# Thinning the TensorE waits in the expert-list pipeline (row transposes and down projections)

A Trainium2 kernel in raw Bass, reviewed for correctness before it was run.

## The reference

~~~python
import numpy as np
import jax
import jax.numpy as jnp
def _softmax(x, axis=-1):
    return jax.nn.softmax(x, axis=axis)
def _gelu(x):
    return jax.nn.gelu(x, approximate=True)
def _silu(x):
    return jax.nn.silu(x)
def _sigmoid(x):
    return jax.nn.sigmoid(x)
def _layernorm(x, axis=-1, eps=1e-05):
    m = jnp.mean(x, axis=axis, keepdims=True)
    v = jnp.var(x, axis=axis, keepdims=True)
    return (x - m) / jnp.sqrt(v + eps)
def _scatter_add(tgt, idx, src, axis=0):
    return tgt.at[idx].add(src)
def _segment_sum(src, seg, n):
    return jax.ops.segment_sum(src, seg, n)
kernel_name = 'mk_vit_tower_cls_d1_tok_img1024_r4_720e75'
def setup_inputs(seed: int=0):
    np.random.seed(seed)
    _w = jnp.asarray
    def _rec_inputs():
        import jax
        import jax.numpy as jnp
        _rk = jax.random.key(seed)
        x = -0.00016672 + 0.999947 * jax.random.normal(jax.random.fold_in(_rk, 1), (32, 3, 96, 96), jnp.float32)
        cls_tok = 0.02 * jax.random.normal(jax.random.fold_in(_rk, 5), (1, 1, 256), jnp.float32)
        return (x, cls_tok)
    x, cls_tok = _rec_inputs()
    def _L0_tok_setup():
        import jax, jax.numpy as jnp
        import numpy as np
        IMAGE_SIZE = 96
        PATCH = 16
        N_EMBD = 256
        C = 3
        N_PATCHES = (IMAGE_SIZE // PATCH) ** 2
        PATCH_DIM = C * PATCH * PATCH
        key = jax.random.key(seed)
        kx, kw, kb, kp = jax.random.split(key, 4)
        B = 64
        x = jax.random.normal(kx, (B, C, IMAGE_SIZE, IMAGE_SIZE), dtype=jnp.float32)
        bound = 1.0 / np.sqrt(PATCH_DIM)
        W = jax.random.uniform(kw, (N_EMBD, PATCH_DIM), minval=-bound, maxval=bound, dtype=jnp.float32)
        b = jax.random.uniform(kb, (N_EMBD,), minval=-bound, maxval=bound, dtype=jnp.float32)
        pos_embd = jax.random.normal(kp, (1, N_PATCHES, N_EMBD), dtype=jnp.float32) * 0.02
        return {'x': x, 'W': W, 'b': b, 'pos_embd': pos_embd}
    _L0_tok_all = _L0_tok_setup()
    _L0_tok_in = {k: v for k, v in _L0_tok_all.items() if k in ('W', 'b', 'pos_embd')}
    del _L0_tok_all
    def _L0_attn_setup():
        import jax, jax.numpy as jnp
        import numpy as np
        B, N, EMBED, HEADS = (1, 512, 256, 16)
        HD = EMBED // HEADS
        BASE = 10000.0
        EPS = 1e-05
        def _rope(t):
            d = t.shape[-1]
            n = t.shape[-2]
            inv_freq = 1.0 / BASE ** (jnp.arange(0, d, 2, dtype=jnp.float32) / d)
            pos = jnp.arange(n, dtype=jnp.float32)
            ang = pos[:, None] * inv_freq[None, :]
            cos = jnp.concatenate([jnp.cos(ang), jnp.cos(ang)], axis=-1)
            sin = jnp.concatenate([jnp.sin(ang), jnp.sin(ang)], axis=-1)
            t1, t2 = (t[..., :d // 2], t[..., d // 2:])
            rot = jnp.concatenate([-t2, t1], axis=-1)
            return t * cos + rot * sin
        key = jax.random.key(seed)
        ks = jax.random.split(key, 7)
        s = EMBED ** (-0.5)
        return {'x': jax.random.normal(ks[0], (B, N, EMBED), dtype=jnp.float32), 'Wq': jax.random.normal(ks[1], (EMBED, EMBED), dtype=jnp.float32) * s, 'Wk': jax.random.normal(ks[2], (EMBED, EMBED), dtype=jnp.float32) * s, 'Wv': jax.random.normal(ks[3], (EMBED, EMBED), dtype=jnp.float32) * s, 'Wo': jax.random.normal(ks[4], (EMBED, EMBED), dtype=jnp.float32) * s, 'Wg1': jax.random.normal(ks[5], (EMBED, HD), dtype=jnp.float32) * s, 'Wg2': jax.random.normal(ks[6], (HD, EMBED), dtype=jnp.float32) * HD ** (-0.5), 'ln_w': jnp.ones((EMBED,), dtype=jnp.float32), 'ln_b': jnp.zeros((EMBED,), dtype=jnp.float32)}
    _L0_attn_all = _L0_attn_setup()
    _L0_attn_in = {k: v for k, v in _L0_attn_all.items() if k in ('Wq', 'Wk', 'Wv', 'Wo', 'Wg1', 'Wg2', 'ln_w', 'ln_b')}
    del _L0_attn_all
    def _L0_ffn_setup():
        import jax, jax.numpy as jnp
        import numpy as np
        HIDDEN = 256
        N_EXPERTS = 32
        MOE_I = 128
        N_GROUP = 4
        TOPK_GROUP = 2
        TOP_K = 6
        N_LOCAL_GROUPS = 16
        ANCHOR_I = 64
        SHARED_I = 128
        ROUTED_SCALE = 0.2
        ANCHOR_ALPHA = 0.1
        BATCH, SEQ = (1, 256)
        def _moe_forward(hidden_states, gate_weight, gate_bias, w_gate, w_up, w_down, shared_w_gate, shared_w_up, shared_w_down, anchor_w_gate, anchor_w_up, anchor_w_down):
            B, S, H = hidden_states.shape
            x = hidden_states.reshape(-1, H)
            T = x.shape[0]
            E = gate_weight.shape[0]
            L = anchor_w_gate.shape[0]
            logits = x @ gate_weight.T
            scores = jax.nn.sigmoid(logits)
            sc = scores + gate_bias
            grp = sc.reshape(T, N_GROUP, E // N_GROUP)
            group_scores = jax.lax.top_k(grp, 2)[0].sum(-1)
            _, gidx = jax.lax.top_k(group_scores, TOPK_GROUP)
            gmask = jax.nn.one_hot(gidx, N_GROUP, dtype=sc.dtype).sum(1)
            emask = jnp.repeat(gmask, E // N_GROUP, axis=1)
            masked = jnp.where(emask > 0, sc, -jnp.inf)
            _, topidx = jax.lax.top_k(masked, TOP_K)
            tw = jnp.take_along_axis(scores, topidx, axis=-1)
            tw = tw / (tw.sum(-1, keepdims=True) + 1e-20) * ROUTED_SCALE
            g = jnp.einsum('th,ehi->tei', x, w_gate)
            u = jnp.einsum('th,ehi->tei', x, w_up)
            eo = jnp.einsum('tei,eih->teh', jax.nn.silu(g) * u, w_down)
            cw = (jax.nn.one_hot(topidx, E, dtype=x.dtype) * tw[..., None]).sum(1)
            routed = jnp.einsum('te,teh->th', cw, eo)
            shared = jax.nn.silu(x @ shared_w_gate) * (x @ shared_w_up) @ shared_w_down
            lg = topidx[:, 0] // (E // L)
            ag = jnp.einsum('th,lhi->tli', x, anchor_w_gate)
            au = jnp.einsum('th,lhi->tli', x, anchor_w_up)
            ao = jnp.einsum('tli,lih->tlh', jax.nn.silu(ag) * au, anchor_w_down)
            acw = jax.nn.one_hot(lg, L, dtype=x.dtype)
            anchor = jnp.einsum('tl,tlh->th', acw, ao)
            out = routed + shared + ANCHOR_ALPHA * anchor
            return out.reshape(B, S, H)
        key = jax.random.key(seed)
        ks = jax.random.split(key, 13)
        s = 0.02
        return {'hidden_states': jax.random.normal(ks[0], (BATCH, SEQ, HIDDEN), jnp.float32), 'gate_weight': s * jax.random.normal(ks[1], (N_EXPERTS, HIDDEN), jnp.float32), 'gate_bias': s * jax.random.normal(ks[2], (N_EXPERTS,), jnp.float32), 'w_gate': s * jax.random.normal(ks[3], (N_EXPERTS, HIDDEN, MOE_I), jnp.float32), 'w_up': s * jax.random.normal(ks[4], (N_EXPERTS, HIDDEN, MOE_I), jnp.float32), 'w_down': s * jax.random.normal(ks[5], (N_EXPERTS, MOE_I, HIDDEN), jnp.float32), 'shared_w_gate': s * jax.random.normal(ks[6], (HIDDEN, SHARED_I), jnp.float32), 'shared_w_up': s * jax.random.normal(ks[7], (HIDDEN, SHARED_I), jnp.float32), 'shared_w_down': s * jax.random.normal(ks[8], (SHARED_I, HIDDEN), jnp.float32), 'anchor_w_gate': s * jax.random.normal(ks[9], (N_LOCAL_GROUPS, HIDDEN, ANCHOR_I), jnp.float32), 'anchor_w_up': s * jax.random.normal(ks[10], (N_LOCAL_GROUPS, HIDDEN, ANCHOR_I), jnp.float32), 'anchor_w_down': s * jax.random.normal(ks[11], (N_LOCAL_GROUPS, ANCHOR_I, HIDDEN), jnp.float32)}
    _L0_ffn_all = _L0_ffn_setup()
    _L0_ffn_in = {k: v for k, v in _L0_ffn_all.items() if k in ('gate_weight', 'gate_bias', 'w_gate', 'w_up', 'w_down', 'shared_w_gate', 'shared_w_up', 'shared_w_down', 'anchor_w_gate', 'anchor_w_up', 'anchor_w_down')}
    del _L0_ffn_all
    return {'x': x, 'cls_tok': cls_tok, 'L0_tok_W': _L0_tok_in['W'], 'L0_tok_b': _L0_tok_in['b'], 'L0_tok_pos_embd': _L0_tok_in['pos_embd'], 'L0_attn_Wq': _L0_attn_in['Wq'], 'L0_attn_Wk': _L0_attn_in['Wk'], 'L0_attn_Wv': _L0_attn_in['Wv'], 'L0_attn_Wo': _L0_attn_in['Wo'], 'L0_attn_Wg1': _L0_attn_in['Wg1'], 'L0_attn_Wg2': _L0_attn_in['Wg2'], 'L0_attn_ln_w': _L0_attn_in['ln_w'], 'L0_attn_ln_b': _L0_attn_in['ln_b'], 'L0_ffn_gate_weight': _L0_ffn_in['gate_weight'], 'L0_ffn_gate_bias': _L0_ffn_in['gate_bias'], 'L0_ffn_w_gate': _L0_ffn_in['w_gate'], 'L0_ffn_w_up': _L0_ffn_in['w_up'], 'L0_ffn_w_down': _L0_ffn_in['w_down'], 'L0_ffn_shared_w_gate': _L0_ffn_in['shared_w_gate'], 'L0_ffn_shared_w_up': _L0_ffn_in['shared_w_up'], 'L0_ffn_shared_w_down': _L0_ffn_in['shared_w_down'], 'L0_ffn_anchor_w_gate': _L0_ffn_in['anchor_w_gate'], 'L0_ffn_anchor_w_up': _L0_ffn_in['anchor_w_up'], 'L0_ffn_anchor_w_down': _L0_ffn_in['anchor_w_down']}
def reference(x, cls_tok, L0_tok_W, L0_tok_b, L0_tok_pos_embd, L0_attn_Wq, L0_attn_Wk, L0_attn_Wv, L0_attn_Wo, L0_attn_Wg1, L0_attn_Wg2, L0_attn_ln_w, L0_attn_ln_b, L0_ffn_gate_weight, L0_ffn_gate_bias, L0_ffn_w_gate, L0_ffn_w_up, L0_ffn_w_down, L0_ffn_shared_w_gate, L0_ffn_shared_w_up, L0_ffn_shared_w_down, L0_ffn_anchor_w_gate, L0_ffn_anchor_w_up, L0_ffn_anchor_w_down):
    import jax
    import jax.numpy as jnp
    def _L0_tok_ref(x, W, b, pos_embd):
        import jax, jax.numpy as jnp
        import numpy as np
        IMAGE_SIZE = 96
        PATCH = 16
        N_EMBD = 256
        C = 3
        N_PATCHES = (IMAGE_SIZE // PATCH) ** 2
        PATCH_DIM = C * PATCH * PATCH
        B, Cc, H, Wd = x.shape
        p = PATCH
        Hp, Wp = (H // p, Wd // p)
        patches = x.reshape(B, Cc, Hp, p, Wp, p)
        patches = patches.transpose(0, 2, 4, 1, 3, 5)
        patches = patches.reshape(B, Hp * Wp, Cc * p * p)
        out = jnp.einsum('bnd,ed->bne', patches, W) + b + pos_embd
        return out
    def _L0_attn_ref(x, Wq, Wk, Wv, Wo, Wg1, Wg2, ln_w, ln_b):
        import jax, jax.numpy as jnp
        import numpy as np
        B, N, EMBED, HEADS = (1, 512, 256, 16)
        HD = EMBED // HEADS
        BASE = 10000.0
        EPS = 1e-05
        def _rope(t):
            d = t.shape[-1]
            n = t.shape[-2]
            inv_freq = 1.0 / BASE ** (jnp.arange(0, d, 2, dtype=jnp.float32) / d)
            pos = jnp.arange(n, dtype=jnp.float32)
            ang = pos[:, None] * inv_freq[None, :]
            cos = jnp.concatenate([jnp.cos(ang), jnp.cos(ang)], axis=-1)
            sin = jnp.concatenate([jnp.sin(ang), jnp.sin(ang)], axis=-1)
            t1, t2 = (t[..., :d // 2], t[..., d // 2:])
            rot = jnp.concatenate([-t2, t1], axis=-1)
            return t * cos + rot * sin
        b, n, _ = x.shape
        q = jax.nn.silu(x @ Wq)
        k = jax.nn.silu(x @ Wk)
        v = x @ Wv
        split = lambda t: t.reshape(b, n, HEADS, HD).transpose(0, 2, 1, 3)
        q, k, v = (split(q), split(k), split(v))
        q = _rope(q)
        k = _rope(k)
        energy = jnp.einsum('bhnd,bhmd->bhnm', q, k)
        mask = jnp.tril(jnp.ones((n, n), dtype=energy.dtype))
        energy = energy * mask
        out = jnp.einsum('bhnm,bhmd->bhnd', energy, v)
        out = out.transpose(0, 2, 1, 3).reshape(b, n, EMBED)
        gate = jax.nn.sigmoid(x @ Wg1 @ Wg2)
        out = out * gate
        mu = out.mean(axis=-1, keepdims=True)
        var = ((out - mu) ** 2).mean(axis=-1, keepdims=True)
        out = (out - mu) / jnp.sqrt(var + EPS) * ln_w + ln_b
        return out @ Wo
    def _L0_ffn_ref(hidden_states, gate_weight, gate_bias, w_gate, w_up, w_down, shared_w_gate, shared_w_up, shared_w_down, anchor_w_gate, anchor_w_up, anchor_w_down):
        import jax, jax.numpy as jnp
        import numpy as np
        HIDDEN = 256
        N_EXPERTS = 32
        MOE_I = 128
        N_GROUP = 4
        TOPK_GROUP = 2
        TOP_K = 6
        N_LOCAL_GROUPS = 16
        ANCHOR_I = 64
        SHARED_I = 128
        ROUTED_SCALE = 0.2
        ANCHOR_ALPHA = 0.1
        BATCH, SEQ = (1, 256)
        def _moe_forward(hidden_states, gate_weight, gate_bias, w_gate, w_up, w_down, shared_w_gate, shared_w_up, shared_w_down, anchor_w_gate, anchor_w_up, anchor_w_down):
            B, S, H = hidden_states.shape
            x = hidden_states.reshape(-1, H)
            T = x.shape[0]
            E = gate_weight.shape[0]
            L = anchor_w_gate.shape[0]
            logits = x @ gate_weight.T
            scores = jax.nn.sigmoid(logits)
            sc = scores + gate_bias
            grp = sc.reshape(T, N_GROUP, E // N_GROUP)
            group_scores = jax.lax.top_k(grp, 2)[0].sum(-1)
            _, gidx = jax.lax.top_k(group_scores, TOPK_GROUP)
            gmask = jax.nn.one_hot(gidx, N_GROUP, dtype=sc.dtype).sum(1)
            emask = jnp.repeat(gmask, E // N_GROUP, axis=1)
            masked = jnp.where(emask > 0, sc, -jnp.inf)
            _, topidx = jax.lax.top_k(masked, TOP_K)
            tw = jnp.take_along_axis(scores, topidx, axis=-1)
            tw = tw / (tw.sum(-1, keepdims=True) + 1e-20) * ROUTED_SCALE
            g = jnp.einsum('th,ehi->tei', x, w_gate)
            u = jnp.einsum('th,ehi->tei', x, w_up)
            eo = jnp.einsum('tei,eih->teh', jax.nn.silu(g) * u, w_down)
            cw = (jax.nn.one_hot(topidx, E, dtype=x.dtype) * tw[..., None]).sum(1)
            routed = jnp.einsum('te,teh->th', cw, eo)
            shared = jax.nn.silu(x @ shared_w_gate) * (x @ shared_w_up) @ shared_w_down
            lg = topidx[:, 0] // (E // L)
            ag = jnp.einsum('th,lhi->tli', x, anchor_w_gate)
            au = jnp.einsum('th,lhi->tli', x, anchor_w_up)
            ao = jnp.einsum('tli,lih->tlh', jax.nn.silu(ag) * au, anchor_w_down)
            acw = jax.nn.one_hot(lg, L, dtype=x.dtype)
            anchor = jnp.einsum('tl,tlh->th', acw, ao)
            out = routed + shared + ANCHOR_ALPHA * anchor
            return out.reshape(B, S, H)
        return _moe_forward(hidden_states, gate_weight, gate_bias, w_gate, w_up, w_down, shared_w_gate, shared_w_up, shared_w_down, anchor_w_gate, anchor_w_up, anchor_w_down)
    h = _L0_tok_ref(x, L0_tok_W, L0_tok_b, L0_tok_pos_embd)
    h = jnp.concatenate([jnp.broadcast_to(cls_tok, (h.shape[0], 1, h.shape[2])), h], axis=1)
    h = h + _L0_attn_ref(_layernorm(h, axis=-1), L0_attn_Wq, L0_attn_Wk, L0_attn_Wv, L0_attn_Wo, L0_attn_Wg1, L0_attn_Wg2, L0_attn_ln_w, L0_attn_ln_b)
    h = h + _L0_ffn_ref(_layernorm(h, axis=-1), L0_ffn_gate_weight, L0_ffn_gate_bias, L0_ffn_w_gate, L0_ffn_w_up, L0_ffn_w_down, L0_ffn_shared_w_gate, L0_ffn_shared_w_up, L0_ffn_shared_w_down, L0_ffn_anchor_w_gate, L0_ffn_anchor_w_up, L0_ffn_anchor_w_down)
    return h
_drawn_inputs = setup_inputs
def setup_inputs(seed=0):
    import zlib
    import numpy as np
    out = dict(_drawn_inputs(seed))
    spreads = {'L0_attn_ln_w': (1.0, 0.2), 'L0_attn_ln_b': (0.0, 0.1)}
    factors = {'L0_ffn_gate_weight': 8.0,
     'L0_ffn_gate_bias': 8.0,
     'L0_ffn_w_gate': 8.0,
     'L0_ffn_w_up': 8.0,
     'L0_ffn_w_down': 8.0,
     'L0_ffn_shared_w_gate': 5.806,
     'L0_ffn_shared_w_up': 5.765,
     'L0_ffn_shared_w_down': 5.711,
     'L0_ffn_anchor_w_gate': 8.0,
     'L0_ffn_anchor_w_up': 8.0,
     'L0_ffn_anchor_w_down': 8.0}
    for name, (base, spread) in spreads.items():
        noise = np.random.default_rng([zlib.crc32(name.encode()), seed]).standard_normal(out[name].shape)
        drawn = base * np.exp(spread * noise) if base else spread * noise
        out[name] = jnp.asarray(drawn.astype(out[name].dtype))
    for name, factor in factors.items():
        out[name] = (out[name] * factor).astype(out[name].dtype)
    return out
~~~

## The kernel before

This version passed the check below.

Parts that the change does not touch are left out, as marked.

~~~python
from contextlib import ExitStack
import numpy as np
import concourse.bass as bass
from concourse import mybir
F32 = mybir.dt.float32
I32 = mybir.dt.int32
U32 = mybir.dt.uint32
ALU = mybir.AluOpType
ACT = mybir.ActivationFunctionType
AX = mybir.AxisListType
P = 128
D = 256
KC = D // P
IMAGES, PATCHES = 32, 36
SEQ = PATCHES + 1
TOKENS = IMAGES * SEQ
PC = 3 * 16 * 16 // P
HEADS, HD = 16, 16
TT = 3 * SEQ
TP = 112
TILES = [TT] * (IMAGES // 3) + [IMAGES % 3 * SEQ]
NT = len(TILES)
BLOCKS = [[0, 1, 2, 3], [4, 5, 6, 7], [8, 9, 10]]
BT = 4 * TT
EPS = 1e-5
EXPERTS, GROUPS, TOPK = 32, 4, 6
GE = EXPERTS // GROUPS
ANCHORS = 16
LISTS = EXPERTS + ANCHORS
CHOICES = TOPK + 1
ROUTED_SCALE, ANCHOR_ALPHA = 0.2, 0.1
WX = 3 * D
LIST_ROWS = TOKENS
DUMMY_ROW = LISTS * LIST_ROWS
ROW = D + LISTS + 1
ROUTED_TILES = (TOKENS * TOPK + EXPERTS * (P - 1)) // P
ANCHOR_TILES = (TOKENS + ANCHORS * (P - 1)) // P
XT = ROUTED_TILES + ANCHOR_TILES
CH = 4
FILL_ROW = NT * TP
SUM_ROWS = 11 * P
LATE = [17, 26, 42, LISTS]
FIN_DVE = 7
assert FILL_ROW + P <= SUM_ROWS
BIG = 3.0e38
# ... lines 46 to 48 left out
def build(nc, pt, wt, posr, brow, wqkv, wo, wg1, wg2, lnwb, gwt, gbias, sgu, sd, wx,
          ident_c, cmask_c, hmask_c, cs_c, before_c, small_c, out):
    with ExitStack() as ctx:
        def sb(name, shape, dt=F32):
            return ctx.enter_context(nc.sbuf_tensor(name, shape, dt))
        def sem(name):
            return ctx.enter_context(nc.semaphore(name))
        W = sb("W", [P, LISTS * WX])
        taken = [LATE[0] * WX]
        def early(shape):
            n = int(np.prod(shape))
            v = W[:, taken[0]:taken[0] + n]
            taken[0] += n
# ... lines 62 to 142 left out
        G = later(4 * ROW).rearrange("p (u r) -> p u r", u=4)
        GT = later(2 * D).rearrange("p (u k s) -> p u k s", u=2, k=KC)
        S = later(2 * P).rearrange("p (u s) -> p u s", u=2)
        H = later(2 * P).rearrange("p (u s) -> p u s", u=2)
        HT = later(2 * P).rearrange("p (u s) -> p u s", u=2)
        Y = later(4 * D).rearrange("p (u s) -> p u s", u=4)
# ... lines 149 to 153 left out
        B = [ctx.enter_context(nc.psum_tensor(f"B{i}", [P, 512], F32)) for i in range(8)]
        rows_d = nc.dram_tensor("rows_d", [DUMMY_ROW + P, ROW], F32).ap()
        sums_d = [nc.dram_tensor(f"sums{c}_d", [SUM_ROWS, D], F32).ap() for c in range(CH)]
# ... lines 157 to 173 left out
        g_ld = [sem(f"g_ld{u}") for u in range(4)]
        T_ps, gt_ok, U_ps, silu_ok, H_ok, HT_ps, HT_ok, D_ps, Y_ok = (
            sem("T_ps"), sem("gt_ok"), sem("U_ps"), sem("silu_ok"), sem("H_ok"), sem("HT_ps"), sem("HT_ok"),
            sem("D_ps"), sem("Y_ok"))
        added = [sem(f"added{c}") for c in range(CH)]
        meta_ok, tok_ok = sem("meta_ok"), sem("tok_ok")
# ... lines 180 to 199 left out
        EMBED_BANK = [0, 1, 2, 3]
        EMBED_BANK_LATER = [6, 7, 6, 7]
        @block.sync
        def _(sp):
# ... lines 204 to 242 left out
            def load_rows(i, u=None):
                u = i if u is None else u
                if not isinstance(i, int) or i >= 4:
                    sp.wait_ge(T_ps, i - 3)
                    sp.wait_ge(meta_ok, i - 3)
# ... lines 248 to 264 left out
        def _(pool):
# ... lines 266 to 298 left out
            def add_rows(i, u=None):
                c = i % CH if u is None else u
                pool.wait_ge(Y_ok, i + 1)
                if not isinstance(i, int) or i >= CH:
                    pool.wait_ge(added[c], (i - c) * (16 // CH))
                pool.nop(nofuse=True)
# ... lines 305 to 317 left out
        def _(pe):
# ... lines 319 to 321 left out
                if t >= 2:
                    pe.wait_ge(h2_ok, t - 1)
                for k in range(KC):
                    m = pe.matmul(B[4 + t % 2][0:n, 0:D], ynT[:, t % 2, k, 0:n], w_o[:, k, :],
                                  start=k == 0, stop=k == KC - 1)
                m.then_inc(wo_ps, 1)
            def route(t):
                n, r = TILES[t], t * TT
                pe.wait_ge(x2T_ok, t + 1)
                if t >= 2:
                    pe.wait_ge(rt_ok, t - 1)
                for k in range(KC):
                    m = pe.matmul(B[t % 2][0:n, 0:EXPERTS], x2T[:, k, r:r + n], w_route[:, k, :],
                                  start=k == 0, stop=k == KC - 1)
                m.then_inc(rt_ps, 1)
            def rank(t):
                n, at = TILES[t], t % 4 * P
                pe.wait_ge(ch_ok, t + 1)
                pe.matmul(B[7][0:n, at:at + LISTS], before[0:n, 0:n], chosen[0:n, t % 4, :], start=True, stop=True)
                pe.matmul(B[7][:, at + LISTS:at + 2 * LISTS], ones[0:n, :], chosen[0:n, t % 4, :],
                          start=True, stop=True).then_inc(rank_ps, 1)
            def embed(t, bank):
                n, b = TILES[t], t // 4
                pe.wait_ge(ld[f"patch{b}"], 16)
                for c in range(PC):
                    m = pe.matmul(B[bank][0:n, 0:D], patches[:, b % 2, c, cols(t):cols(t) + n], w_patch[:, c, :],
                                  start=c == 0, stop=c == PC - 1)
                m.then_inc(emb_ps, 1)
            def transpose2(bank, src, n, done):
                for k in range(KC):
                    m = pe.transpose(bank[:, k * TT:k * TT + n], src[0:n, k * P:(k + 1) * P], ident[0:n, 0:n])
                m.then_inc(done, 1)
            def project(t):
                n = TILES[t]
                for ps, lo, hi, done in ((B[4 + t % 2], 0, 2 * D, qk_ps), (B[6 + t % 2], 2 * D, 3 * D, v_ps)):
                    for k in range(KC):
                        m = pe.matmul(ps[0:n, 0:hi - lo], xnT[:, k, cols(t):cols(t) + n], w_qkv[:, k, lo:hi],
                                      start=k == 0, stop=k == KC - 1)
                    m.then_inc(done, 1)
                if t >= 2:
                    pe.wait_ge(gate_ok, t - 1)
                for k in range(KC):
                    m = pe.matmul(B[t % 2][0:HD, D:D + n], w_g1[:, k, :], xnT[:, k, cols(t):cols(t) + n],
                                  start=k == 0, stop=k == KC - 1)
                m.then_inc(g1_ps, 1)
            def gate(t):
                n = TILES[t]
                pe.wait_ge(g1_ok, t + 1)
                if t >= 2:
                    pe.wait_ge(gate_ok, t - 1)
                pe.matmul(B[t % 2][0:n, 0:D], g1T[:, t % 2, 0:n], w_g2[:, :], start=True, stop=True).then_inc(gate_ps, 1)
            def qk_transpose(t):
                n = TILES[t]
                pe.wait_ge(rope_ok, t + 1)
                if t >= 2:
                    pe.wait_ge(qkT_ok, t - 1)
                for k in range(2 * KC):
                    m = pe.transpose(B[2 + t % 2][:, k * TT:k * TT + n], qk[0:n, t % 4, k * P:(k + 1) * P],
                                     ident[0:n, 0:n])
                m.then_inc(qkT_ps, 1)
            def energies(t):
                n = TILES[t]
                for g in range(4):
                    i = 4 * t + g
                    if g % 2 == 0:
                        pe.wait_ge(qh_ok, 2 * t + g // 2 + 1)
                    if i >= 3:
                        pe.wait_ge(en_ok, i - 2)
                    pe.matmul(B[4 + i % 3][0:n, 0:4 * n], kT[:, t % 2, g // 2, 0:n],
                              q_heads[:, t % 2, 4 * g:4 * g + 4, 0:n],
                              start=True, stop=True).then_inc(en_ps, 1)
            def attend(t):
                n = TILES[t]
                pe.wait_ge(en_ok, 4 * t + 4)
                if t >= 2:
                    pe.wait_ge(og_ok, t - 1)
                for hd in range(HEADS):
                    m = pe.matmul(B[t % 2][0:n, hd * HD:(hd + 1) * HD], energy[0:n, t % 2, hd, 0:n],
                                  v_sb[0:n, t % 4, hd * HD:(hd + 1) * HD], start=True, stop=True)
                m.then_inc(av_ps, 1)
            for c in range(PC):
                pe.wait_ge(chunk[c], 32)
                for t in BLOCKS[0]:
                    m = pe.matmul(B[EMBED_BANK[t]][0:TILES[t], 0:D], patches[:, 0, c, cols(t):cols(t) + TILES[t]],
                                  w_patch[:, c, :], start=c == 0, stop=c == PC - 1)
                    if c == PC - 1:
                        m.then_inc(emb_ps, 1)
            pe.wait_ge(ld["consts"], 16 * 4)
            pe.wait_ge(ini, 4)
            for b, tiles in enumerate(BLOCKS):
                t0, t1 = tiles[0], tiles[-1] + 1
                for t in tiles:
                    pe.wait_ge(xn_ok, t + 1)
                    if t >= 2:
                        pe.wait_ge(xnT_ok, t - 1)
                    transpose2(B[2 + t % 2], xn[:, t % 4, :], TILES[t], xnT_ps)
                if b == 0:
                    pe.wait_ge(ld["rest"], 16 * 11)
                else:
                    pe.wait_ge(rt_ok, t0)
                for t in tiles:
                    pe.wait_ge(xnT_ok, t + 1)
                    if t >= 2:
                        pe.wait_ge(qk_ok, t - 1)
                        pe.wait_ge(v_ok, t - 1)
                        pe.wait_ge(g1_ok, t - 1)
                    project(t)
                    if t > t0:
                        gate(t - 1)
                    if t == t0 + 2:
                        qk_transpose(t0)
                gate(t1 - 1)
                qk_transpose(t0 + 1)
                if b:
                    pe.wait_ge(v_ok, t1)
                    for t in BLOCKS[b - 1]:
                        rank(t)
                pe.wait_ge(qk_ok, t1)
                pe.wait_ge(v_ok, t1)
                for t in tiles:
                    if t > t0 and t + 1 < t1:
                        qk_transpose(t + 1)
                    energies(t)
                    if t == t0:
                        pe.wait_ge(gate_ok, t1)
                    if t > t0:
                        attend(t - 1)
                attend(t1 - 1)
                following = BLOCKS[b + 1] if b + 1 < len(BLOCKS) else []
                if b:
                    pe.wait_ge(slot_ok, t0)
                for t in following[:2]:
                    embed(t, EMBED_BANK_LATER[t % 4])
                for t in tiles:
                    pe.wait_ge(yn_ok, t + 1)
                    if t >= 2:
                        pe.wait_ge(ynT_ok, t - 1)
                    transpose2(B[2 + t % 2], xn[:, t % 4, :], TILES[t], ynT_ps)
                    if t > t0:
                        out_project(t - 1)
                out_project(t1 - 1)
                for t in following[2:]:
                    pe.wait_ge(h_emb, t - 1)
                    embed(t, EMBED_BANK_LATER[t % 4])
                for t in tiles:
                    pe.wait_ge(x2_ok, t + 1)
                    if t >= 2:
                        pe.wait_ge(x2T_ok, t - 1)
                    transpose2(B[2 + t % 2], xrow[:, t, :], TILES[t], x2T_ps)
                    if t > t0:
                        route(t - 1)
                route(t1 - 1)
            def s_up(t):
                n, r = TILES[t], t * TT
                if t >= 2:
                    pe.wait_ge(sh_ok, t - 1)
                for k in range(KC):
                    m = pe.matmul(B[4 + t % 2][0:n, 0:D], x2T[:, k, r:r + n], w_sgu[:, k, :],
                                  start=k == 0, stop=k == KC - 1)
                m.then_inc(sgu_ps, 1)
            def s_transpose(t):
                n = TILES[t]
                pe.wait_ge(sh_ok, t + 1)
                if t >= 2:
                    pe.wait_ge(shT_ok, t - 1)
                pe.transpose(B[2 + t % 2][:, 0:n], H[0:n, t % 2, :], ident[0:n, 0:n]).then_inc(shT_ps, 1)
            def s_down(t):
                n = TILES[t]
                pe.wait_ge(shT_ok, t + 1)
                if t >= 2:
                    pe.wait_ge(hs_ok, t - 1)
                pe.matmul(B[t % 2][0:n, 0:D], HT[:, t % 2, 0:n], w_sd[:, :],
                          start=True, stop=True).then_inc(sd_ps, 1)
            pe.wait_ge(h2_ok, NT)
            pe.wait_ge(rt_ok, NT)
            s_up(0)
            s_up(1)
            for t in BLOCKS[-1]:
                rank(t)
            for t in range(NT):
                if t >= 2:
                    s_up(t)
                if t >= 1:
                    s_transpose(t - 1)
                if t >= 2:
                    s_down(t - 2)
            s_transpose(NT - 1)
            s_down(NT - 2)
            s_down(NT - 1)
            pe.wait_ge(cols_ok, 1)
            for q in range(3):
                pe.matmul(B[6][0:1, q * P:(q + 1) * P], tcol[:, q:q + 1], ident[:, :], start=True, stop=True)
            pe.matmul(B[6][:, 3 * P:4 * P], ones[:, :], dups[:, :], start=True, stop=True).then_inc(table_ps, 1)
            pe.wait_ge(ld["lists"], 16)
            for part in range(3):
                pe.wait_ge(ld[f"late{part}"], 16)
            pe.wait_ge(table_ok, 1)
            pe.wait_ge(hs_ok, NT)
            pe.wait_ge(shT_ok, NT)
            def turn_rows(i, u):
                if not isinstance(i, int) or i >= 2:
                    pe.wait_ge(gt_ok, i - 1)
                pe.wait_ge(g_ld[u % 4], (i - u % 4) * 4 + 16)
                for k in range(KC):
                    m = pe.transpose(B[u % 2][:, k * P:(k + 1) * P], G[:, u % 4, k * P:(k + 1) * P], ident[:, :])
                m.then_inc(T_ps, 1)
            def up(i, u, e):
                pe.wait_ge(gt_ok, i + 1)
                for k in range(KC):
                    m = pe.matmul(B[2 + u % 2][:, 0:D], GT[:, u % 2, k, :], W[:, bass.ds(e, WX)][:, k * D:(k + 1) * D],
                                  start=k == 0, stop=k == KC - 1)
                m.then_inc(U_ps, 1)
            def turn_hidden(i, u):
                pe.wait_ge(H_ok, i + 1)
                pe.transpose(B[4 + u % 2][:, 0:P], H[:, u % 2, :], ident[:, :]).then_inc(HT_ps, 1)
            def down(i, u, e):
                pe.wait_ge(HT_ok, i + 1)
                if not isinstance(i, int) or i >= 2:
                    pe.wait_ge(Y_ok, i - 1)
                pe.matmul(B[6 + u % 2][:, 0:D], HT[:, u % 2, :], W[:, bass.ds(e, WX)][:, KC * D:(KC + 1) * D],
                          start=True, stop=True).then_inc(D_ps, 1)
            held = {}
            def weights_of(i, u):
                if u not in held:
                    held[u] = entry(mybir.EngineType.PE, 0, i, (LISTS - 1) * WX)
                return held[u]
            def list_tile(i, u=None):
                if u in (None, 0):
                    held.clear()
                u = i if u is None else u + 4
                up(i, u, weights_of(i, u))
                if not isinstance(i, int) or i >= 1:
                    turn_hidden(i - 1, u - 1)
                if not isinstance(i, int) or i >= 2:
                    down(i - 2, u - 2, weights_of(i - 2, u - 2))
                if not isinstance(i, int) or i + 2 < XT:
                    turn_rows(i + 2, u + 2)
            turn_rows(0, 0)
            turn_rows(1, 1)
            groups(pe, list_tile, XT)
            held.clear()
            turn_hidden(XT - 1, XT - 1)
            down(XT - 2, XT - 2, weights_of(XT - 2, XT - 2))
            down(XT - 1, XT - 1, weights_of(XT - 1, XT - 1))
        @block.scalar
        def _(act):
            for c in range(1, PC, 2):
                load_chunk(act, c)
            def gate_tanh(t):
                n = TILES[t]
                act.wait_ge(gate_ps, t + 1)
                act.activation(gate_th[0:n, t % 4, :], B[t % 2][0:n, 0:D], ACT.Tanh, scale=0.5).then_inc(gate_ok, 1)
            def copy2(dst, bank, n, s, v, done):
                act.wait_ge(s, v)
                act.copy(dst, bank[:, 0:KC * TT].rearrange("p (k t) -> p k t", k=KC)[:, :, 0:n]).then_inc(done, 1)
            def normal(dst, src, t, done):
                n = TILES[t]
                act.activation(dst, src, ACT.Identity, scale=nwt[0:n, 1, t % 4:t % 4 + 1],
                               bias=nwt[0:n, 3, t % 4:t % 4 + 1]).then_inc(done, 1)
            def qk_copy(t):
                n = TILES[t]
                act.wait_ge(qkT_ps, t + 1)
                if t >= 2:
                    act.wait_ge(en_ps, 4 * (t - 1))
                act.copy(qT[:, t % 2, :, 0:n], B[2 + t % 2][:, 0:KC * TT]
                         .rearrange("p (k t) -> p k t", k=KC)[:, :, 0:n])
                act.copy(kT[:, t % 2, :, 0:n], B[2 + t % 2][:, KC * TT:2 * KC * TT]
                         .rearrange("p (k t) -> p k t", k=KC)[:, :, 0:n]).then_inc(qkT_ok, 1)
            for b, tiles in enumerate(BLOCKS):
                t0, t1 = tiles[0], tiles[-1] + 1
                def x_copy(t):
                    copy2(xnT[:, :, cols(t):cols(t) + TILES[t]], B[2 + t % 2], TILES[t], xnT_ps, t + 1, xnT_ok)
                act.wait_ge(ln_ok, 3 * b + 1)
                if b:
                    act.wait_ge(ynT_ps, t0)
                for t in tiles:
                    normal(xn[0:TILES[t], t % 4, :], h[0:TILES[t], t, :], t, xn_ok)
                    if t > t0:
                        x_copy(t - 1)
                x_copy(t1 - 1)
                for t in tiles:
                    n = TILES[t]
                    act.wait_ge(qk_ps, t + 1)
                    act.activation(qk[0:n, t % 4, :], B[4 + t % 2][0:n, :], ACT.Silu).then_inc(qk_ok, 1)
                    act.wait_ge(v_ps, t + 1)
                    act.copy(v_sb[0:n, t % 4, :], B[6 + t % 2][0:n, 0:D]).then_inc(v_ok, 1)
                    act.wait_ge(g1_ps, t + 1)
                    if t >= 2:
                        act.wait_ge(gate_ps, t - 1)
                    act.copy(g1T[:, t % 2, 0:n], B[t % 2][0:HD, D:D + n]).then_inc(g1_ok, 1)
                    if t > t0:
                        gate_tanh(t - 1)
                    if t == t0 + 2:
                        qk_copy(t0)
                gate_tanh(t1 - 1)
                for t in tiles[1:]:
                    qk_copy(t)
                def yn_copy(t):
                    n = TILES[t]
                    act.wait_ge(ynT_ps, t + 1)
                    if t >= 2:
                        act.wait_ge(wo_ps, t - 1)
                    for k in range(KC):
                        m = act.activation(ynT[:, t % 2, k, 0:n], B[2 + t % 2][:, k * TT:k * TT + n], ACT.Identity,
                                           scale=ln_wb[:, k, 0:1], bias=ln_wb[:, k, 1:2])
                    m.then_inc(ynT_ok, 1)
                act.wait_ge(ln_ok, 3 * b + 2)
                for t in tiles:
                    normal(xn[0:TILES[t], t % 4, :], xn[0:TILES[t], t % 4, :], t, yn_ok)
                    if t > t0:
                        yn_copy(t - 1)
                yn_copy(t1 - 1)
                def x2_copy(t):
                    n, r = TILES[t], t * TT
                    copy2(x2T[:, :, r:r + n], B[2 + t % 2], n, x2T_ps, t + 1, x2T_ok)
                act.wait_ge(ln_ok, 3 * b + 3)
                for t in tiles:
                    normal(xrow[0:TILES[t], t, 0:D], h[0:TILES[t], t, :], t, x2_ok)
                    if t > t0:
                        x2_copy(t - 1)
                x2_copy(t1 - 1)
                for t in tiles:
                    n = TILES[t]
                    act.wait_ge(rt_ps, t + 1)
                    if b:
                        act.wait_ge(ch_done, b)
                    act.activation(sig[0:n, t % 4, :], B[t % 2][0:n, 0:EXPERTS], ACT.Sigmoid).then_inc(rt_ok, 1)
            def s_silu(t):
                n = TILES[t]
                act.wait_ge(sgu_ps, t + 1)
                if t >= 2:
                    act.wait_ge(sh_ok, t - 1)
                act.activation(S[0:n, t % 2, :], B[4 + t % 2][0:n, 0:P], ACT.Silu).then_inc(ssilu_ok, 1)
            def s_copy(t):
                n = TILES[t]
                act.wait_ge(shT_ps, t + 1)
                if t >= 2:
                    act.wait_ge(sd_ps, t - 1)
                act.copy(HT[:, t % 2, 0:n], B[2 + t % 2][:, 0:n]).then_inc(shT_ok, 1)
            s_silu(0)
            s_silu(1)
            for t in range(NT):
                if t >= 2:
                    s_silu(t)
                if t >= 1:
                    s_copy(t - 1)
            s_copy(NT - 1)
            def hidden_silu(i, u=None):
                v = i if u is None else u
                act.wait_ge(U_ps, i + 1)
                if not isinstance(i, int) or i >= 2:
                    act.wait_ge(H_ok, i - 1)
                act.activation(S[:, v % 2, :], B[2 + v % 2][:, 0:P], ACT.Silu).then_inc(silu_ok, 1)
                if not isinstance(i, int) or i >= 2:
                    weigh(i - 2, v + 2)
            def weigh(i, v):
                act.wait_ge(D_ps, i + 1)
                act.wait_ge(meta_ok, i + 1)
                if not isinstance(i, int) or i >= CH:
                    act.wait_ge(added[v % 4], (i - v % 4) * (16 // CH))
                act.activation(Y[:, v % 4, :], B[6 + v % 2][:, 0:D], ACT.Copy, scale=wcol[:, bass.ds(i, 1)]).then_inc(Y_ok, 1)
            groups(act, hidden_silu, XT)
            weigh(XT - 2, XT - 2)
            weigh(XT - 1, XT - 1)
        @block.vector
        def _(dve):
            count, norms = [0], [0]
            def step(ins):
                count[0] += 1
                ins.then_inc(dchain, 1)
                dve.wait_ge(dchain, count[0])
            def stat(src, t):
                n = TILES[t]
                step(dve.bn_stats(stats[0:n, t % 4, :], src))
                step(dve.bn_aggr(mv[0:n, t % 4, :], stats[0:n, t % 4, :]))
            def deviations(k, eps):
                v, y, a = nwt[:, 0, 0:k], nwt[:, 1, 0:k], nwt[:, 2, 0:k]
                vi, yi, ai_ = nwt_i[:, 0, 0:k], nwt_i[:, 1, 0:k], nwt_i[:, 2, 0:k]
                step(dve.tensor_scalar(v, mv[:, 0:k, 1], eps, None, ALU.add))
                step(dve.tensor_scalar(ai_, vi, 1, None, ALU.logical_shift_right))
                step(dve.tensor_scalar(yi, ai_, -1.0, float(0x5F3759DF), ALU.mult, ALU.add))
                for _ in range(3):
                    step(dve.scalar_tensor_tensor(a, y, -0.5, y, ALU.mult, ALU.mult))
                    step(dve.tensor_tensor(a, a, v, ALU.mult))
                    step(dve.scalar_tensor_tensor(y, a, 1.5, y, ALU.add, ALU.mult))
                norms[0] += 1
                dve.scalar_tensor_tensor(nwt[:, 3, 0:k], mv[:, 0:k, 0], -1.0, y, ALU.mult, ALU.mult).then_inc(ln_ok, 1)
                dve.wait_ge(ln_ok, norms[0])
            def choose(b):
                t0, k, n = BLOCKS[b][0], len(BLOCKS[b]), TT
                t1 = t0 + k
                s, sct = sig[0:n, 0:k, :], sc[0:n, 0:k, :]
                g0, g1, g2, g3 = (gs[0:n, q, 0:GROUPS * k] for q in range(4))
                by_group = sct.rearrange("p k (g e) -> p (k g) e", g=GROUPS)
                pair = [n, k, GROUPS, GROUPS]
                g0_t = g0.rearrange("p (k g) -> p k g", k=k)
                ahead, tie = cmp[0:n, 0, 0:k], cmp[0:n, 1, 0:k]
                dve.wait_ge(rt_ok, t1)
                if t0:
                    dve.wait_ge(rank_ps, t0)
                step(dve.tensor_tensor(sct, s, bias_rt[0:n, :].unsqueeze(1).to_broadcast([n, k, EXPERTS]), ALU.add))
                for g in range(GROUPS * k):
                    m = dve.max(top8[0:n, g, :], by_group[:, g, :])
                step(m)
                step(dve.tensor_tensor(g0, top8[0:n, 0:GROUPS * k, 0], top8[0:n, 0:GROUPS * k, 1], ALU.add))
                others, own = g0_t.unsqueeze(2).to_broadcast(pair), g0_t.unsqueeze(3).to_broadcast(pair)
                dve.tensor_tensor(ahead, others, own, ALU.is_gt)
                step(dve.tensor_tensor(tie, others, own, ALU.is_equal))
                step(dve.tensor_tensor(tie, tie, tri4[0:n, :].rearrange("p (a b) -> p a b", a=GROUPS)
                                       .unsqueeze(1).to_broadcast(pair), ALU.mult))
                step(dve.tensor_tensor(ahead, ahead, tie, ALU.add))
                step(dve.reduce_sum(g1.rearrange("p (k g) -> p k g", k=k), ahead, axis=AX.X))
                step(dve.tensor_scalar(g2, g1, 2.0, None, ALU.is_lt))
                step(dve.tensor_scalar(g3, g2, BIG, -BIG, ALU.mult, ALU.add))
                step(dve.tensor_tensor(by_group, by_group, g2.unsqueeze(2).to_broadcast([n, GROUPS * k, GE]), ALU.mult))
                step(dve.tensor_tensor(by_group, by_group, g3.unsqueeze(2).to_broadcast([n, GROUPS * k, GE]), ALU.add))
                for u in range(k):
                    m = dve.max(tv[0:n, u, :], sc[0:n, u, :])
                step(m)
# ... lines 741 to 912 left out
            def take_rows(i, v):
                dyn = not isinstance(i, int)
                dve.wait_ge(T_ps, i + 1)
                if dyn or i >= 2:
                    dve.wait_ge(U_ps, i - 1)
                dve.tensor_copy(GT[:, v % 2, :, :].rearrange("p k s -> p (k s)"), B[v % 2][:, 0:D]).then_inc(gt_ok, 1)
                at = entry(mybir.EngineType.DVE, 2, i, ROW - 1)
                dve.tensor_tensor(wcol[:, bass.ds(i, 1)], G[:, v % 4, bass.ds(at, 1)], fresh[:, bass.ds(i, 1)], ALU.mult)
                dve.tensor_copy(tok_of[:, bass.ds(i, 1)], G_i[:, v % 4, ROW - 1:ROW]).then_inc(meta_ok, 1)
            def hidden_copy(i, v):
                dve.wait_ge(HT_ps, i + 1)
                if not isinstance(i, int) or i >= 2:
                    dve.wait_ge(D_ps, i - 1)
                dve.tensor_copy(HT[:, v % 2, :], B[4 + v % 2][:, 0:P]).then_inc(HT_ok, 1)
            def tile_steps(i, u=None):
                v = i if u is None else u + 4
                dyn = not isinstance(i, int)
                dve.wait_ge(silu_ok, i + 1)
                if dyn or i >= 2:
                    dve.wait_ge(HT_ps, i - 1)
                dve.tensor_tensor(H[:, v % 2, :], S[:, v % 2, :], B[2 + v % 2][:, P:2 * P], ALU.mult).then_inc(H_ok, 1)
                if dyn or i >= 1:
                    hidden_copy(i - 1, v - 1)
                if dyn or i + 2 < XT:
                    take_rows(i + 2, v + 2)
            take_rows(0, 0)
# ... lines 939 to 947 left out
def host_layout(a):
# ... lines 949 to 967 left out
    return dict(
        pt=chunks(patches.reshape(PC * P, TOKENS)), wt=chunks(f["L0_tok_W"].T),
        posr=np.tile(pos, (3, 1)), brow=np.tile(bias, (3, 1)),
        wqkv=chunks(np.concatenate([wq, wk, wv], 1)), wo=chunks(f["L0_attn_Wo"]), wg1=chunks(f["L0_attn_Wg1"]),
        wg2=f["L0_attn_Wg2"], lnwb=chunks(np.stack([f["L0_attn_ln_w"], f["L0_attn_ln_b"]], 1)),
        gwt=chunks(f["L0_ffn_gate_weight"].T), gbias=np.tile(f["L0_ffn_gate_bias"], (P, 1)),
# ... lines 974 to 992 left out
def kernel(**inputs):
# ... lines 994 to 997 left out
    for name, a in {**host_layout(inputs), **constants()}.items():
        a = np.ascontiguousarray(a)
        arrays[f"in_{name}"] = a
        args[name] = nc.dram_tensor(f"in_{name}", a.shape, mybir.dt.from_np(a.dtype), kind="ExternalInput").ap()
    out = nc.dram_tensor("out_h", (FILL_ROW, D), F32, kind="ExternalOutput").ap()
# ... lines 1003 to 1007 left out
~~~

## The change

The expert-list loop runs as a software pipeline over TensorE, ScalarE and VectorE, with double-buffered PSUM banks for the row transposes, the up projection, the hidden transpose and the down projection. The change drops two bank-reuse waits on TensorE, one on `gt_ok` in `turn_rows` and one on `Y_ok` in `down`. Other waits already order those reuses through the pipeline's skew. Fewer semaphore waits leave TensorE a shorter instruction stream per list tile.

~~~diff
--- before.py
+++ after.py
@@ -518,10 +518,8 @@
             pe.wait_ge(table_ok, 1)
             pe.wait_ge(hs_ok, NT)
             pe.wait_ge(shT_ok, NT)
             def turn_rows(i, u):
-                if not isinstance(i, int) or i >= 2:
-                    pe.wait_ge(gt_ok, i - 1)
                 pe.wait_ge(g_ld[u % 4], (i - u % 4) * 4 + 16)
                 for k in range(KC):
                     m = pe.transpose(B[u % 2][:, k * P:(k + 1) * P], G[:, u % 4, k * P:(k + 1) * P], ident[:, :])
                 m.then_inc(T_ps, 1)
@@ -535,10 +533,8 @@
                 pe.wait_ge(H_ok, i + 1)
                 pe.transpose(B[4 + u % 2][:, 0:P], H[:, u % 2, :], ident[:, :]).then_inc(HT_ps, 1)
             def down(i, u, e):
                 pe.wait_ge(HT_ok, i + 1)
-                if not isinstance(i, int) or i >= 2:
-                    pe.wait_ge(Y_ok, i - 1)
                 pe.matmul(B[6 + u % 2][:, 0:D], HT[:, u % 2, :], W[:, bass.ds(e, WX)][:, KC * D:(KC + 1) * D],
                           start=True, stop=True).then_inc(D_ps, 1)
             held = {}
             def weights_of(i, u):
~~~

## The check

The check is the build for the chip, then a run in the instruction-level simulator with its race detector on. The run must end, and the outputs must be finite and agree with the reference within bounds. The ways it can end:

A. it passes
B. a data race: two accesses to the same memory (SBUF, PSUM or DRAM) that nothing orders, a PSUM bank conflict among them
C. a semaphore race: a wait that different increments can meet, or an increment or clear that is not ordered with a wait and can change what the wait sees
D. deadlock or hang: instructions wait on each other for ever, whether the build finds the cycle, the simulator stops, or the run times out
E. NaN or inf turns up in an output or on the way
F. wrong values: finite, but they differ from the reference by more than the check allows
G. a read of memory that was never written or still holds another tile's data, or an access out of bounds
H. the build refuses the kernel: no space, an operand or instruction that the hardware rules do not allow, or a check of the builder such as low-precision accumulation
I. the chip stops the program with an error

## The review, before the run

Only two waits go, so the question is whether each bank reuse is still ordered for every tile. XT is 87 + 25 = 112, so tiles run 0..111, and the tail after `groups(pe, list_tile, XT)` needs its own check.

**`turn_rows`, banks B[0] and B[1].** PE writes B[i%2], and DVE reads it in `take_rows` and then increments `gt_ok`. The removed wait was `gt_ok >= i-1`. `turn_rows(i+2)` is reached only from `list_tile(i)`, whose first step is `up`, with `pe.wait_ge(gt_ok, i + 1)`. That is the value the removed wait asked for at i+2, on the same engine and earlier in program order. Calls 0 and 1 never had the wait. This removal is redundant for every trip, the last `turn_rows(111)` included.

**G slots.** `turn_rows` keeps its `g_ld` wait, and reloads wait on `T_ps`. Unchanged.

**`down`, banks B[6] and B[7], steady state.** PE writes B[6+i%2]. ACT reads it in `weigh(i)`, which increments `Y_ok`. `down(i)` must follow `weigh(i-2)`.
- `down(i)` runs in `list_tile(i+2)`, after `turn_hidden(i+1)`, which waits `H_ok >= i+2`.
- That increment comes from `tile_steps(i+1)`, after `dve.wait_ge(silu_ok, i + 1)` evaluated at i+1, so `silu_ok >= i+2`.
- That increment is the SiLU of `hidden_silu(i+1)`. ACT issued `weigh(i-2)` before it, at the end of `hidden_silu(i)`.

The chain relies on a later ACT completion covering an earlier ACT instruction. The passing version already relies on that: in `qk_copy` only the second copy increments. The steady state is therefore ordered without `Y_ok`.

**`down`, tail.** After the loop PE runs `turn_hidden(111)`, `down(110)`, `down(111)`.
- `down(110)` writes B[6] and needs `weigh(108)`. ACT issues that in `hidden_silu(110)`, before SiLU 111. `H_ok >= 112` implies `silu_ok >= 112`, so this is ordered.
- `down(111)` writes B[7] and needs `weigh(109)`. ACT issues that inside `hidden_silu(111)`, after the activation that brings `silu_ok` to 112. No SiLU 112 exists to cover it.

The remaining waits in front of `down(111)` are these. `HT_ok >= 112` comes from `hidden_copy(111)`, which needs `HT_ps >= 112` and `D_ps >= 110`. `HT_ps` 112 needs `H_ok` 112, which needs `silu_ok` 112. `D_ps >= 110` says that `down(109)` wrote B[7], not that ACT read it. None of these passes through `Y_ok` 110.

`weigh(109)` can also be held by `act.wait_ge(added[v % 4], ...)`, which here is `added[1] >= 432`, the completion of `add_rows(105)`. While ACT sits there, DVE can form H and copy HT, and PE can issue `down(111)` with `start=True` into B[7]. Tile 109 would then be scaled from tile 111's product, or the two engines would meet in the bank. The Trainium skill's page "PSUM — Partial Sum Buffer" says that a TensorE write and a ScalarE read on one bank and quadrant at the same time are not arbitrated and raise a collision error.

The only escape is a wait before the final `hidden_copy(111)` in the omitted DVE lines 939–947. Nothing in the old design needed one there, because PE held the `Y_ok` wait itself.

**Other points.**
- HT reuse: `hidden_copy` waits `D_ps >= i-1`. Safe.
- H and S reuse: `tile_steps` waits on `HT_ps`, and `hidden_silu` waits on `H_ok`. Safe.
- Y reuse: ACT waits on `added`, pool waits on `Y_ok`. Unchanged.
- First use of B[6] and B[7] by `down(0)` and `down(1)`: the removed wait never applied there.
- Counts: no increment was removed, so no remaining wait can starve.
- Shapes, dtypes, initialisation and numerics: untouched.

The place that deserves the least trust is `down(XT - 1, ...)` against `weigh(XT - 3)` on B[7]. A detector that follows semaphore ordering should report it whatever the simulated timing. If it reports only actual overlap, the version could pass or give wrong rows.

Chances: A 0.17, B 0.73, C 0.01, D 0.01, E 0.01, F 0.05, G 0.01, H 0.005, I 0.005.

Forecast: B

## The result

The version failed with a data race.

~~~text
PsumBankConflict: PSUM bank conflict (core 0): PE WRITE(B7) and the earlier Activation READ(B7) both use PSUM bank 7, partitions 0-31, and nothing orders them: the earlier instruction is Activation instruction #404 and engine PE is only synchronized with Activation instructions through #403. Two engines may not access one 2048-byte PSUM bank within the same 32-partition quadrant at the same time, reads included and whether or not their bytes overlap (here partitions 0-127 on Activation and 0-127 on PE): the bank is one single-ported RAM per partition and the hardware does not arbitrate. On trn2 the NEFF runs to completion and NRT reports TRAINIUM_NC_ERROR_TYPE_PSUM_COLLISION (NRT_EXEC_COMPLETED_WITH_ERR, code 1004), a colliding read can return corrupted data and a colliding Activation or DVE write is mostly dropped; measured for every pairing of a PE write, an Activation read or write and a DVE read or write in one block, clean across quadrants and across banks. Order the two with a semaphore wait, or put them on different banks. (neuron-cc's scheduler fences such pairs, in a pass concourse does not run; Tile serializes the accesses to each PSUM bank.)
Prior Instruction I-2579 : ACT Activation wait:S[added1]>=432 out=[dt.float32@e_sb_set+2756:[[3552, 128], [1, 256]]] in=[dt.float32@B7_set:[[512, 128], [1, 256]], 0, dt.float32@wcol_set+109:[[112, 128], [1, 1]], 0] func=ActivationFunctionType.Copy  update:S[Y_ok]++1
Current Instruction I-2098 :  PE Matmult out=[dt.float32@B7_set:[[512, 128], [1, 256]]] in=[dt.float32@W_set:R[PE_tmp_2096][[36864, 128], [1, 256]], dt.float32@e_sb_set+2372:[[3552, 128], [1, 128]]] start_tensor_calc=True stop_tensor_calc=True tile_size=(128, 128) tile_position=(0, 0)  update:S[D_ps]++1
~~~

## The repair

A later version passed the same check. Against the failing version:

~~~diff
--- before.py
+++ after.py
@@ -552,18 +552,19 @@
                     down(i - 2, u - 2, weights_of(i - 2, u - 2))
                 if not isinstance(i, int) or i + 2 < XT:
                     turn_rows(i + 2, u + 2)
             turn_rows(0, 0)
             turn_rows(1, 1)
             groups(pe, list_tile, XT)
             held.clear()
             turn_hidden(XT - 1, XT - 1)
             down(XT - 2, XT - 2, weights_of(XT - 2, XT - 2))
+            pe.wait_ge(Y_ok, XT - 2)
             down(XT - 1, XT - 1, weights_of(XT - 1, XT - 1))
         @block.scalar
         def _(act):
             for c in range(1, PC, 2):
                 load_chunk(act, c)
             def gate_tanh(t):
                 n = TILES[t]
                 act.wait_ge(gate_ps, t + 1)
                 act.activation(gate_th[0:n, t % 4, :], B[t % 2][0:n, 0:D], ACT.Tanh, scale=0.5).then_inc(gate_ok, 1)
~~~

## Why

**The lines.** In `down`, the change removes `pe.wait_ge(Y_ok, i - 1)`. That wait kept TensorE from writing `B[6 + u % 2]` before ScalarE had read the product of two tiles earlier out of the same bank. `weigh` does that read and adds one to `Y_ok`.

**Why the loop survives.** XT is 87 + 25 = 112. Inside the loop, `down(i)` is issued in `list_tile(i + 2)`, after `turn_hidden(i + 1)`, which waits for `H_ok` to reach i + 2. VectorE raises `H_ok` only after `silu_ok` has reached i + 2, so SiLU i + 1 is complete. ScalarE issued `weigh(i - 2)` at the end of `hidden_silu(i)`, one step before that SiLU, so the read is covered.

**Why the tail does not.** After the loop come `turn_hidden(111)`, `down(110)` and `down(111)`.

- `down(110)` needs `weigh(108)`, which ScalarE issues before SiLU 111. `turn_hidden(111)` waits for `H_ok >= 112`, which implies SiLU 111, so this one is ordered.
- `down(111)` needs `weigh(109)`. ScalarE issues that at the end of `hidden_silu(111)`, after SiLU 111. There is no SiLU 112 whose completion could cover it.

The remaining wait in `down(111)` is `HT_ok >= 112`. Behind it stand `HT_ps` and `D_ps >= 110` (needed by `hidden_copy(111)`), then `H_ok` and `silu_ok >= 112`. `D_ps >= 110` says that `down(109)` has written B[7], not that ScalarE has read it.

**The message.** The ScalarE instruction reads B7, uses `wcol_set+109` and waits for `S[added1]>=432`. This is `weigh(109)`: 109 % 4 is 1 and (109 − 1) × 4 is 432. It waits for `D_ps >= 110`, so `down(109)` is already done when it reads. The only later write by `down` to B7 is `down(111)`, so that is the PE instruction. Its `HT` operand is the odd slot: from the printed order of `HT` and `Y`, `Y[1]` at 2756 puts `HT[1]` at 2372. The count "through #403" against read #404 fits SiLU 111 followed directly by `weigh(109)`; the numbers themselves are not counted out here.

The message calls the read the earlier instruction, so in this simulation it came first. What was missing was the ordering.

**The repair.** The single added line is `pe.wait_ge(Y_ok, XT - 2)` in front of `down(XT - 1, ...)`. Its value is 110, exactly what the deleted wait asked for at i = 111. `weigh` adds one per tile in order, so 110 means that `weigh(0)` to `weigh(109)` are complete. This is a real edge from reader to writer, so it cures the fault and does not merely quiet the check. It cannot block for ever on its own account: `weigh(109)` needs `down(109)`, which TensorE issues earlier, inside the loop.

The repair restores neither the `gt_ok` wait in `turn_rows` nor the `Y_ok` wait for the other tiles. The repaired version passes, so those removals were not the fault. In `turn_rows`, the wait `pe.wait_ge(gt_ok, i + 1)` in `up` already gave the same value.

**Not settled.** No run shows whether the failing version would have produced wrong values.

## On a chip

Yes, it can do harm: the page "PSUM — Partial Sum Buffer" of the Trainium skill and the tool message both say that a TensorE write meeting a ScalarE read in one bank and quadrant is not arbitrated, ends with status 1004 and can corrupt the read. By the code, if `weigh(109)` is held at its `added[1]` wait until `down(111)` has finished, it would scale tile 111's product without any collision. Neither was run on a chip, and nothing happens if the read finishes first; in the simulation the read was the earlier of the two.

## The review in hindsight

The review was right and named the exact pair that the tool reported: `down(111)` against `weigh(109)` on B[7], with ScalarE's wait `added[1] >= 432`.

The step that decided it was checking the tail separately from the steady state. It found that in the steady state the covering instruction for `weigh(i - 2)` is the next SiLU, and then noted for the tail: "No SiLU 112 exists to cover it." It also followed the printed waits still standing in front of `down(111)` and showed that none passes through `Y_ok` 110, in particular that `D_ps >= 110` speaks of a write and not of the read.

It left open whether the detector reports missing ordering or only actual overlap. The message answers that: it refuses the pair because nothing orders the two, with the read as the earlier instruction. The other open point, a possible wait in the VectorE lines left out, could not be closed from the text; the message closes it, since nothing orders the pair.

## What to carry to other kernels

When a wait in a software pipeline is removed because another engine's later step covers it, name that covering instruction for every trip, and check the drained tail by itself. The last trips may have no later step to do the covering. For a bank that is used again, follow the chain back to the reader's completion: a semaphore that counts the earlier write does not show that the bank has been read. A run in which the read happens to come first does not make the pair ordered.
